# A change to a kernel

A Trainium2 kernel in raw Bass. Each change is traced through the code before it is run; then its result is given, and at the end why.

## The inputs

From the reference program:

~~~python
kernel_name = 'mk_audio_tower_d1_tok_audfeat512_r4_32d3b5'
~~~

The reference program's inputs, by name, type and shape:

~~~text
x: float32 [128, 256, 128]
L0_tok_W: float32 [1, 128]
L0_tok_b: float32 [1]
L0_attn_W_Q: float32 [128, 128]
L0_attn_W_K: float32 [128, 128]
L0_attn_W_V: float32 [128, 128]
L0_attn_W_G: float32 [128, 128]
L0_attn_W_O: float32 [128, 128]
L0_attn_gn_weight: float32 [128]
L0_attn_gn_bias: float32 [128]
L0_ffn_Wg: float32 [128, 8]
L0_ffn_W1: float32 [8, 128, 512]
L0_ffn_b1: float32 [8, 512]
L0_ffn_W2: float32 [8, 512, 128]
L0_ffn_b2: float32 [8, 128]
L0_ffn_ln_g: float32 [128]
L0_ffn_ln_b: float32 [128]
L0_ffn_out_g: float32 [128]
L0_ffn_out_b: float32 [128]
~~~

## The kernel

This version passes the check below. Parts that the changes do not touch are left out, as marked.

~~~python
from contextlib import ExitStack
import numpy as np
import concourse.bass as bass
from concourse import mybir
ALU = mybir.AluOpType
ACT = mybir.ActivationFunctionType
# ... lines 7 to 12 stand in the diff
BLOCK, TOPK = 128, 16
ROWS = B * S // BLOCK
HALVES = ROWS // P
T = S // BLOCK * TOPK
TILES = B * T // P
GT = 4
GN = GT * P
G = TILES // GT
HEADS, DH = 8, 16
# ... lines 22 to 27 stand in the diff
RING = 5
C_MASK, C_ID = 0, HEADS * P
C_PAR = C_ID + P
C_ROW8 = C_PAR + 2
# ... lines 32 to 39 stand in the diff
    s, t = p[:, None], p[None, :]
    seen = (s // T == t // T) & (t >= s)
    for h in range(HEADS):
        gamma = 1.0 - 2.0 ** (-5.0 - h)
        c[:, C_MASK + h * P:C_MASK + (h + 1) * P] = np.where(seen, gamma ** np.maximum(t - s, 0), 0.0)
    c[:, C_ID:C_ID + P] = np.eye(P)
    c[:, C_PAR] = DH ** -0.5 * (p // DH % 2 == 0)
    c[:, C_PAR + 1] = DH ** -0.5 * (p // DH % 2 == 1)
    c[:, C_ROW8:C_ROW8 + 8] = p[:, None] % 8 == np.arange(8)
# ... lines 49 to 63 stand in the diff
        def ps(name, shape):
            return ctx.enter_context(nc.psum_tensor(name, shape, F32))
        def sem(name):
            return ctx.enter_context(nc.semaphore(name))
        cst = sb("cst", [P, C_ALL])
        decay = cst[:, C_MASK:C_MASK + HEADS * P].rearrange("p (j n) -> p j n", j=4)
        ident = cst[:, C_ID:C_ID + P]
        tokw = sb("tokw", [P, D])
        tokb = sb("tokb", [P, 1])
        wq_s, wk_s, wo_s = sb("wq_s", [P, D]), sb("wk_s", [P, D]), sb("wo_s", [P, D])
        wvg = sb("wvg", [P, 2, D])
        vmean = sb("vmean", [P, HEADS])
        gnw, gnb = sb("gnw", [P, D]), sb("gnb", [P, D])
# ... lines 77 to 85 stand in the diff
        score2 = sb("score2", [P, BLOCK])
        best = sb("best", [P, TOPK])
        besti = sb("besti", [P, TOPK], U32)
# ... lines 89 to 91 left out
        hsel = sb("hsel", [P, TILES, D])
        stats = sb("stats", [P, 2, GT, 6])
        meanvar = sb("meanvar", [P, GT, 2])
        meanvar2 = sb("meanvar2", [P, GT, 2])
# ... lines 96 to 98 left out
        ln = sb("ln", [P, GT, D])
# ... lines 100 to 103 left out
        gts = sb("gts", [P, GT, D])
        retT = sb("retT", [P, GT, P])
        prob = sb("prob", [P, GT, HEADS, P])
# ... lines 107 to 111 left out
        gate = sb("gate", [P, GT, D])
        normed = sb("normed", [P, GT, D])
        normw = sb("normw", [P, GT, D])
        pre = sb("pre", [P, GT, D])
        th = sb("th", [P, GT, D])
        act_s = sb("act_s", [P, GT, D])
# ... lines 118 to 146 stand in the diff
        ps_ret, ps_a, ps_b, ps_c = bank
        s_cst, s_x0, s_w = sem("s_cst"), sem("s_tokw"), sem("s_weights")
        s_x = [sem(f"s_xchunk{i}") for i in range(RING)]
        s_score = sem("s_score")
        s_top = sem("s_top")
# ... lines 152 to 155 left out
        s_prep = sem("s_prep")
        s_b1t, s_b1 = sem("s_b1t"), sem("s_b1")
# ... lines 158 to 160 left out
        s_qc, s_kc, s_vc, s_gc = (sem(n) for n in ("s_qc", "s_kc", "s_vc", "s_gc"))
        s_sc, s_prob, s_ret, s_retc, s_tret = (sem(n) for n in ("s_sc", "s_prob", "s_ret", "s_retc", "s_tret"))
        s_sq, s_gvar, s_grs = sem("s_sq"), sem("s_gvar"), sem("s_grs")
        s_gate, s_norm, s_normw, s_pre = sem("s_gate"), sem("s_norm"), sem("s_normw"), sem("s_pre")
        s_th, s_act, s_tz, s_zT, s_wo = (sem(n) for n in ("s_th", "s_act", "s_tz", "s_zT", "s_wo"))
        s_stat2, s_rs2, s_nm2, s_xhat, s_hn2 = (sem(n) for n in ("s_stat2", "s_rs2", "s_nm2", "s_xhat", "s_hn2"))
# ... lines 167 to 176 stand in the diff
        down = [pscore[:, i].rearrange("p a b -> p (a b)") for i in range(2)]
        block = ctx.enter_context(nc.Block())
        def chunks_of(half, owner):
            return [half * NCH + k for k in range(NCH) if (k % 3 == 2 or k == 0) == bool(owner)]
        def here(p):
            return not isinstance(p, int) or 0 <= p < G
        def mix_schedule(eng, step):
            for i in range(-2, 3):
                step(i)
            with eng.Fori(3, G - 2) as i:
# ... lines 187 to 192 stand in the diff
                if c in mine:
                    eng.wait_ge(s_used, mine.index(c) + 1)
        def scored(eng, half):
            for owner, s_used in enumerate((s_score, s_scoreA)):
                eng.wait_ge(s_used, sum(len(chunks_of(h, owner)) for h in range(half + 1)))
        @block.sync
        def _(sp):
            sp.dma_start(tokw[:, :], tok_w[0].partition_broadcast(P)).then_inc(s_x0, 16)
            sp.dma_start(tokb[:, :], tok_b.partition_broadcast(P)).then_inc(s_x0, 16)
            for c in range(HALVES * NCH):
                half, k = c // NCH, c % NCH
                if c >= RING:
                    used_up(sp, c - RING)
                sp.dma_start(xring[:, c % RING, :], x_chunks[half * P:(half + 1) * P, k, :]).then_inc(s_x[c % RING], 16)
                if c == 3:
                    sp.dma_start(cst[:, :], consts).then_inc(s_cst, 16)
            sp.wait_ge(s_w0, 6)
# ... lines 210 to 224 stand in the diff
            nc.gpsimd.memset(halves[:, :], -0.5).then_inc(s_half, 1)
            pool.wait_ge(s_half, 1)
            def power(dst, base):
                return nc.gpsimd.tensor_tensor(dst, base, halves[:, 0:base.shape[1]], ALU.pow)
            def products(half):
                for c in chunks_of(half, 1):
                    pool.wait_ge(s_x[c % RING], 16 * (c // RING + 1))
                    rows = xring[:, c % RING, :].rearrange("p (t d) -> p t d", d=D)
                    nc.gpsimd.tensor_tensor(rows, rows, tokw[:, :].unsqueeze(1).to_broadcast([P, CH, D]),
                                            ALU.mult).then_inc(s_prod, 1)
            def gather(g):
                for t in range(g * GT, (g + 1) * GT):
# ... lines 237 to 242 stand in the diff
                        pool.wait_ge(s_pre, i - 1)
                    pool.wait_ge(s_gc, i)
                    nc.gpsimd.tensor_tensor(gate[:, :, :], gts[:, :, :],
                                            gnb[:, :].unsqueeze(1).to_broadcast([P, GT, D]), ALU.add).then_inc(s_gate, 1)
                if isinstance(i, int) and i == 2:
                    pool.wait_ge(s_index, 2)
                    for g in range(G // 2, G):
                        gather(g)
                if here(i - 2):
                    pool.wait_ge(s_stat2, (i - 2) * 2 + 2)
                    power(rstd2[:, :], var2[:, :]).then_inc(s_rs2, 1)
                    power(rstd3[:, :], var3[:, :]).then_inc(s_rs2, 1)
                if here(i - 1):
                    pool.wait_ge(s_gvar, i)
                    power(grstd[:, :], gvar2[:, :]).then_inc(s_grs, 1)
                    pool.wait_ge(s_norm, i)
                    nc.gpsimd.tensor_tensor(normw[:, :, :], normed[:, :, :],
# ... lines 260 to 269 stand in the diff
            for g in range(G // 2):
# ... lines 271 to 279 stand in the diff
                     (gnw[:, :], gn_w.partition_broadcast(P)), (gnb[:, :], gn_b.partition_broadcast(P)),
                     (outg[:, :], out_g.partition_broadcast(P)), (outb[:, :], out_b.partition_broadcast(P)),
                     (lng[:, :], ln_g.unsqueeze(1)), (lnb[:, :], ln_b.unsqueeze(1)),
                     (b1_rows[:, :], b1.rearrange("e (c p) -> (e c) p", p=P)), (b2_s[:, :, :], b2.unsqueeze(0))]
# ... lines 284 to 288 left out
            def sums(half):
                for c in chunks_of(half, 1):
                    act.wait_ge(s_prod, [n for h in range(HALVES) for n in chunks_of(h, 1)].index(c) + 1)
                    for t in range(CH):
                        row = xring[:, c % RING, t * D:(t + 1) * D]
# ... lines 294 to 296 left out
            def step(i):
# ... lines 298 to 320 left out
                if here(i + 1):
                    act.wait_ge(s_t1, i + 2)
                    nc.scalar.activation(lnT[:, :], ps_b[:, :], ACT.Copy).then_inc(s_lnT, 1)
                if here(i - 2):
# ... lines 325 to 330 stand in the diff
                    last.then_inc(s_xhat, 1)
                    for j in range(GT):
# ... lines 333 to 340 stand in the diff
                    nc.scalar.activation(kT[:, :], ps_b[:, :], ACT.Copy).then_inc(s_kc, 1)
                    act.wait_ge(s_q, i + 2)
                    for odd in range(2):
                        nc.scalar.activation(qeo[:, :, odd, :], ps_c[:, :].rearrange("p (t n) -> p t n", t=GT), ACT.Copy,
                                             scale=cst[:, C_PAR + odd:C_PAR + odd + 1]).then_inc(s_qc, 1)
# ... lines 346 to 348 left out
                if here(i + 2):
# ... lines 350 to 352 left out
                    for j in range(GT):
                        last = nc.scalar.activation(ln[:, j, :], hsel_g(i + 2, j), ACT.Identity,
                                                    scale=rstd1[:, j:j + 1], bias=nm1[:, j:j + 1])
# ... lines 356 to 359 left out
            sums(1)
# ... lines 361 to 376 stand in the diff
            wv_heads = wvg[:, 0, :].rearrange("p (h d) -> p h d", h=HEADS)
            nc.vector.tensor_reduce(vmean[:, :], wv_heads, AX_X, ALU.add).then_inc(s_w0, 1)
            dve.wait_ge(s_w0, 1)
            nc.vector.scalar_tensor_tensor(out=wv_heads, in0=vmean[:, :].unsqueeze(2).to_broadcast([P, HEADS, DH]),
# ... lines 381 to 388 left out
            nc.vector.tensor_tensor(b2rest2[:, :, :], b2rest[:, :, :], b2mid[:, :, :], ALU.subtract).then_inc(s_w0, 1)
            dve.wait_ge(s_w0, 5)
# ... lines 391 to 399 stand in the diff
                steps += 1
                instruction.then_inc(s_top, 1)
                dve.wait_ge(s_top, steps)
            def scores(chunks):
                for c in chunks:
                    half = c // NCH
                    dve.wait_ge(s_x[c % RING], 16 * (c // RING + 1))
                    for t in range(CH):
                        n = c % NCH * CH + t
                        row = xring[:, c % RING, t * D:(t + 1) * D]
                        last = nc.vector.tensor_tensor_reduce(
                            out=row, in0=row, in1=tokw[:, :],
                            scale=1.0, scalar=0.0, op0=ALU.mult, op1=ALU.add, accum_out=score[:, half, n:n + 1])
# ... lines 413 to 429 left out
            def statistics(stats_, meanvar_, rows):
                for j in range(GT):
                    nc.vector.bn_stats(stats_[:, j, :], rows[j])
                dve.drain()
                for j in range(GT):
                    nc.vector.bn_aggr(meanvar_[:, j, :], stats_[:, j, :])
                dve.drain()
            def hsel_g(g, j):
                return hsel[:, ds(g * GT + j, 1), :].rearrange("p a d -> p (a d)")
            def minus_mean(dst, meanvar_, rstd):
                return nc.vector.scalar_tensor_tensor(out=dst, in0=meanvar_[:, :, 0], scalar=-1.0, in1=rstd,
                                                      op0=ALU.mult, op1=ALU.mult)
# ... lines 442 to 446 left out
            def step(i):
                if here(i):
                    probs(i, 0)
                if here(i - 3):
                    dve.wait_ge(s_r, i - 2)
                    nc.vector.tensor_copy(logit[:, :, :], ps_a[:, 0:GT * E].rearrange("p (t e) -> p t e", e=E)).then_inc(s_logit, 1)
                    dve.drain()
                    for j in range(GT):
                        nc.vector.max(topg[:, j, :], logit[:, j, :])
# ... lines 456 to 464 stand in the diff
                    if i == 1:
                        select(1)
                if here(i - 2):
                    dve.wait_ge(s_wo, i - 1)
                    tiles = hsel[:, ds((i - 2) * GT, GT), :]
# ... lines 470 to 504 left out
                if here(i - 1):
                    dve.wait_ge(s_th, i)
                    nc.vector.scalar_tensor_tensor(out=act_s[:, :, :], in0=th[:, :, :], scalar=1.0, in1=pre[:, :, :],
                                                   op0=ALU.add, op1=ALU.mult).then_inc(s_act, 1)
# ... lines 509 to 514 stand in the diff
            nc.vector.tensor_scalar(esum[:, :], e2[:, :], 1.0, None, ALU.add).then_inc(s_rt, 1)
            dve.wait_ge(s_rt, 2)
# ... lines 517 to 566 stand in the diff
            pe.wait_ge(s_cst, 16)
            pe.transpose(ps_a[:, 0:E * HC], b1_rows[:, :], ident[0:E * HC, 0:E * HC]).then_inc(s_b1t, 1)
# ... lines 569 to 572 left out
            def turn(dst, src, done):
                for j in range(GT):
                    last = pe.transpose(dst[:, j * P:(j + 1) * P], src[:, j, :], ident)
# ... lines 576 to 592 left out
            def step(i):
# ... lines 594 to 604 left out
                if here(i):
# ... lines 606 to 609 left out
                    for j in range(GT):
                        last = pe.matmul(ps_a[:, j * D:(j + 1) * D], lnT[:, j * P:(j + 1) * P], wvg[:, 0, :], start=True, stop=True)
                    last.then_inc(s_v, 1)
                    if here(i - 2):
                        pe.wait_ge(s_zT, i - 1)
# ... lines 615 to 622 stand in the diff
                if here(i - 1):
# ... lines 624 to 655 left out
                if here(i - 2):
# ... lines 657 to 659 left out
                    for j in range(GT):
                        last = pe.matmul(ps_a[:, j * E:(j + 1) * E], xnTg[:, j * P:(j + 1) * P], wgate[:, :], start=True, stop=True)
# ... lines 662 to 696 stand in the diff
def kernel(**inputs):
# ... lines 698 to 700 left out
    arrays = {name: np.ascontiguousarray(inputs[name]) for name in _INS}
    arrays["consts"] = constants()
# ... lines 703 to 707 stand in the diff
~~~

## The check

Each version is built for the chip and then run in the instruction-level simulator with its race detector on. The run must end, and the outputs must be finite and agree with the reference within bounds. A version can fail by a data race, a semaphore race, a deadlock, NaN or inf, wrong values, a read of memory that it has not written, or a refusal by the build. The simulator fills memory that was never written with NaN and refuses most reads of bytes that still belong to an earlier tile.

## Change 1, to the kernel above

~~~diff
--- before.py
+++ after.py
@@ -7,6 +7,7 @@
 F32 = mybir.dt.float32
 BF16 = mybir.dt.bfloat16
 U32 = mybir.dt.uint32
+I32 = mybir.dt.int32
 AX_X = mybir.AxisListType.X
 P = 128
 B, S, D = 128, 256, 128
@@ -22,6 +23,10 @@
 E, HID = 8, 512
 HC = HID // P
 EPS = 1e-5
+REGION = TILES * P + P
+PAIRS = 2 * TILES * P
+SLOTS = 2 * TILES + E - 1
+XW = D + 2
 LOWEST = -3.4028234663852886e38
 CH = 16
 NCH = BLOCK // CH
@@ -32,8 +37,14 @@
 C_ROW16 = C_ROW8 + 8
 C_BASE = C_ROW16 + 16
 C_IOTA = C_BASE + 1
-C_HALF = C_IOTA + E
-C_ALL = C_HALF + 4
+C_REGION = C_IOTA + E
+C_PAD = C_REGION + E
+C_TOKEN = C_PAD + E
+C_TRI8 = C_TOKEN + GT
+C_TILE = C_TRI8 + E * E
+C_SLOT = C_TILE + TILES
+C_EARLIER = C_SLOT + 1
+C_ALL = C_EARLIER + P
 def constants():
     c = np.zeros((P, C_ALL), np.float32)
     p = np.arange(P)
@@ -49,15 +60,22 @@
     c[:, C_ROW16:C_ROW16 + 16] = p[:, None] // 8 == np.arange(16)
     c[:, C_BASE] = BLOCK * p
     c[:, C_IOTA:C_IOTA + E] = np.arange(E)
-    c[:, C_HALF:C_HALF + 4] = -0.5
+    c[:, C_REGION:C_REGION + E] = REGION * np.arange(E)
+    c[:, C_PAD:C_PAD + E] = REGION * np.arange(E) + s
+    c[:, C_TOKEN:C_TOKEN + GT] = 2 * (P * np.arange(GT) + s)
+    c[:, C_TRI8:C_TRI8 + E * E] = (np.arange(E)[None, :] <= np.arange(E)[:, None]).reshape(-1)
+    c[:, C_TILE:C_TILE + TILES] = P * np.arange(TILES)
+    c[:, C_SLOT] = p
+    c[:, C_EARLIER:C_EARLIER + P] = s < t
     return c
 ds = bass.ds
 SMALL = 14
 def program(nc, x, tok_w, tok_b, wq, wk, wv, wg, wo, gn_w, gn_b, ffn_wg, w1, b1, w2, b2,
-            ln_g, ln_b, out_g, out_b, consts, out):
+            ln_g, ln_b, out_g, out_b, consts, out, routed, pairs):
     x_chunks = x.rearrange("b (k c t) d -> (b k) c (t d)", c=NCH, t=CH)
     x_tokens = x.rearrange("b s d -> (b s) d")
     out_groups = out.rearrange("b t d -> (b t) d").rearrange("(g j p) d -> g p j d", j=GT, p=P)
+    pair_groups = pairs.rearrange("(g j p k) d -> g p j k d", j=GT, p=P, k=2)
     with ExitStack() as ctx:
         def sb(name, shape, dt=F32):
             return ctx.enter_context(nc.sbuf_tensor(name, shape, dt))
@@ -77,9 +95,8 @@
         outg, outb = sb("outg", [P, D]), sb("outb", [P, D])
         lng, lnb = sb("lng", [P, 1]), sb("lnb", [P, 1])
         wgate = sb("wgate", [P, E])
-        w1_s = sb("w1_s", [P, E, HID])
+        w1_s = sb("w1_s", [P, E, HID + HC])
         w2_s = sb("w2_s", [P, E, HC, D])
-        b1_s = sb("b1_s", [P, E * HC])
         b1_rows = sb("b1_rows", [E * HC, P])
         xring = sb("xring", [P, RING, CH * D])
         score = sb("score", [P, HALVES, BLOCK])
@@ -118,29 +135,54 @@
         actT = sb("actT", [P, GN])
         var2, rstd2 = sb("var2", [P, GT]), sb("rstd2", [P, GT])
         var3, rstd3 = sb("var3", [P, GT]), sb("rstd3", [P, GT])
-        var4, rstd4 = sb("var4", [P, GT]), sb("rstd4", [P, GT])
+        var4, rstd4 = sb("var4", [P, 2, GT]), sb("rstd4", [P, 2, GT])
         xnTg = sb("xnTg", [P, GN])
         topg, topig = sb("topg", [P, GT, 8]), sb("topig", [P, GT, 8], U32)
         hn2 = sb("hn2", [P, TILES, D])
         xhat = sb("xhat", [P, GT, D])
-        xnT = sb("xnT", [P, G, GN])
         logit = sb("logit", [P, GT, E])
         top12 = sb("top12", [P, TILES, 2])
-        topif = sb("topif", [P, TILES, 2])
         gap = sb("gap", [P, TILES])
         e2 = sb("e2", [P, TILES])
         esum = sb("esum", [P, TILES])
         conf12 = sb("conf12", [P, TILES, 2])
-        pick1, pick2 = sb("pick1", [P, TILES, E]), sb("pick2", [P, TILES, E])
-        conf = sb("conf", [P, TILES, E])
-        hid = xring[:, :, :].rearrange("p a b -> p (a b)")[:, 0:2 * HC * GN].rearrange("p (a c n) -> p a c n", a=2, c=HC)
+        topf = sb("topf", [P, 2, GT])
+        pick = sb("pick", [P, 2, GT, E])
+        chosen = sb("chosen", [P, GT, E], BF16)
+        chosen_sum = sb("chosen_sum", [P, E])
+        before = sb("before", [P, E], BF16)
+        earlier, ones = sb("earlier", [P, P], BF16), sb("ones", [P, P], BF16)
+        rank = sb("rank", [P, GT, E])
+        rank_pick = sb("rank_pick", [P, 2, GT, E])
+        posf = sb("posf", [P, 2, GT])
+        pos = sb("pos", [P, 2 * GT], U32)
+        xrow = sb("xrow", [P, 2, GT, XW])
+        zrow = sb("zrow", [P, XW])
+        count = sb("count", [P, E])
+        padpos = sb("padpos", [P, E], U32)
+        reached, ntiles = sb("reached", [P, E, TILES]), sb("ntiles", [P, E])
+        tri, ends = sb("tri", [P, E, E]), sb("ends", [P, E])
+        passed, jump, jumps = sb("passed", [P, E]), sb("jump", [P, E]), sb("jumps", [P, E])
+        slot_row, slot_e, slot_in = sb("slot_row", [P, 1]), sb("slot_e", [P, 1]), sb("slot_in", [P, 1])
+        slot_cols = sb("slot_cols", [P, 2])
+        table = sb("table", [1, 2 * P], I32)
+        xin = sb("xin", [P, 4, XW])
+        ids, dest = sb("ids", [P, 4, 2], U32), sb("dest", [P, 4], U32)
+        xT = sb("xT", [P, 2, P])
+        w1_now = sb("w1_now", [P, 2, HID + HC])
+        hid = sb("hid", [P, 2, HC, P])
+        yslot = sb("yslot", [P, 4, D])
+        ypair = xring[:, :, :].rearrange("p a b -> p (a b)")[:, 0:G * GT * 2 * D].rearrange(
+            "p (g t k d) -> p g t k d", g=G, t=GT, k=2)
         b2hi, b2mid, b2lo = sb("b2hi", [1, E, D], BF16), sb("b2mid", [1, E, D], BF16), sb("b2lo", [1, E, D], BF16)
         b2rest, b2rest2, b2_s = (hn2[0:1, n * E:(n + 1) * E, :] for n in range(3))
         b2_parts = sb("b2_parts", [3, E, D], BF16)
         ones3 = sb("ones3", [3, P], BF16)
-        acc, y, yw = ln, act_s, xhat
-        yo = sb("yo", [P, 2, GT, D])
-        meanvar3 = sb("meanvar3", [P, GT, 2])
+        acc1 = [th, gts]
+        acc, y, yw = [ln, normed], [act_s, pre], [normw, gate]
+        nm4 = sb("nm4", [P, 2, GT])
+        yo = prob[:, 0].rearrange("p (a t) d -> p a t d", a=2)
+        meanvar3 = [meanvar, meanvar2]
         stats3 = sb("stats3", [P, GT, 6])
         bank = [ps(f"bank{i}", [P, 512]) for i in range(4)]
         pscore = ps("pscore", [P, 4, 2, 2 * P])
@@ -167,10 +209,17 @@
         s_t3, s_xnT, s_r, s_logit, s_tc = (sem(n) for n in ("s_t3", "s_xnT", "s_r", "s_logit", "s_tc"))
         s_rt = sem("s_router")
         s_e2 = sem("s_e2")
-        s_conft, s_confT = sem("s_conft"), sem("s_confT")
-        s_up, s_hid, s_down, s_acc = sem("s_up"), sem("s_hid"), sem("s_down"), sem("s_acc")
-        s_b2 = sem("s_b2")
-        s_y, s_stat3, s_rs3, s_fin = sem("s_y"), sem("s_stat3"), sem("s_rs3"), sem("s_fin")
+        s_pick, s_rank, s_rankc, s_pos, s_row = (sem(n) for n in ("s_pick", "s_rank", "s_rankc", "s_pos", "s_row"))
+        s_scat, s_zrow, s_pad = sem("s_scattered"), sem("s_zero_rows"), sem("s_padded")
+        s_cnt, s_slot, s_tab, s_tabT = sem("s_counts"), sem("s_slot"), sem("s_table"), sem("s_tableT")
+        s_xin = [sem(f"s_xin{u}") for u in range(4)]
+        s_pairs = [sem(f"s_pairs{u}") for u in range(4)]
+        s_ids, s_dest = sem("s_ids"), sem("s_dest")
+        s_xt, s_xTc, s_w1, s_up, s_hid, s_down, s_y = (sem(n) for n in ("s_xt", "s_xTc", "s_w1", "s_up", "s_hid", "s_down", "s_y"))
+        s_load = [sem("s_load0"), sem("s_load1")]
+        s_acc1, s_acc, s_stat3, s_rs4, s_nm4, s_norm4, s_mul4, s_fin = (sem(n) for n in (
+            "s_acc1", "s_acc", "s_stat3", "s_rs4", "s_nm4", "s_norm4", "s_mul4", "s_fin"))
+        s_hb = sem("s_hb")
         s_out = [sem("s_out0"), sem("s_out1")]
         s_half, s_w0, s_parts = sem("s_half"), sem("s_w0"), sem("s_parts")
         s_wbig = sem("s_wbig")
@@ -187,6 +236,20 @@
                 step(i)
             for i in range(G - 2, G + 3):
                 step(i)
+        def repeat(eng, step, count, unroll):
+            last = (count - 1) // unroll
+            for u in range(unroll):
+                step(0, u)
+            with eng.Fori(1, last) as i:
+                for u in range(unroll):
+                    step(i, u)
+            for u in range(count - last * unroll):
+                step(last, u)
+        def exists(n, count):
+            return not isinstance(n, int) or 0 <= n < count
+        def ahead(i, u, by, unroll):
+            i, u = i + (u + by) // unroll, (u + by) % unroll
+            return i * unroll + u, i, u
         def used_up(eng, c):
             for owner, s_used in enumerate((s_score, s_scoreA)):
                 mine = [n for h in range(HALVES) for n in chunks_of(h, owner)]
@@ -210,15 +273,34 @@
             for n, part in enumerate((b2hi, b2mid, b2lo)):
                 sp.dma_start(b2_parts[n:n + 1, :, :], part[:, :, :]).then_inc(s_parts, 16)
             for e in range(E):
-                sp.dma_start(w1_s[:, e, :], w1[e]).then_inc(s_wbig, 16)
+                sp.dma_start(w1_s[:, e, 0:HID], w1[e]).then_inc(s_wbig, 16)
                 sp.dma_start(w2_s[:, e, :, :], w2[e].rearrange("(c p) d -> p c d", p=P)).then_inc(s_wbig, 16)
-            with sp.Fori(0, G // 2) as i:
-                for odd in range(2):
-                    g = i * 2 + odd
-                    sp.wait_ge(s_fin, (g + 1) * (GT + 3))
-                    sp.dma_start(out_groups[g], yo[:, odd, :, :]).then_inc(s_out[odd], 16)
+            sp.wait_ge(s_zrow, 2)
+            sp.dma_start(routed[E * REGION:E * REGION + P, :], zrow[:, :]).then_inc(s_pad, 16)
+            sp.wait_ge(s_tabT, 1)
+            sp.wait_ge(s_scat, 16 * 2 * TILES)
+            sp.wait_ge(s_pad, 16 * (E + 1))
+            def load_slot(i, u):
+                s = i * 4 + u
+                row = sp.value_load(table[0:1, ds(s, 1)], min_val=0, max_val=E * REGION)
+                if exists(s - 4, SLOTS):
+                    sp.wait_ge(s_xt, s - 3)
+                    sp.wait_ge(s_ids, s - 3)
+                sp.dma_start(xin[:, u, :], routed[ds(row, P), :]).then_inc(s_xin[u], 16)
+            repeat(sp, load_slot, SLOTS, 4)
+            for u in range(4):
+                sp.wait_ge(s_pairs[u], 16 * len(range(u, SLOTS, 4)))
+            for g in range(G):
+                if g >= 2:
+                    sp.wait_ge(s_load[g % 2], 16 * (g // 2))
+                sp.dma_start(ypair[:, g, :, :, :], pair_groups[g]).then_inc(s_load[g % 2], 16)
+            def store(i, odd):
+                g = i * 2 + odd
+                sp.wait_ge(s_fin, g + 1)
+                sp.dma_start(out_groups[g], yo[:, odd, :, :]).then_inc(s_out[odd], 16)
+            repeat(sp, store, G, 2)
             for odd in range(2):
-                sp.wait_ge(s_out[odd], 16 * (G // 2) + 1)
+                sp.wait_ge(s_out[odd], 16 * (G // 2))
         @block.gpsimd
         def _(pool):
             nc.gpsimd.memset(vpad[:, :, :, :], 0.0).then_inc(s_zero, 1)
@@ -237,6 +319,12 @@
                     nc.gpsimd.indirect_dma_start(
                         out=hsel[:, t, :], out_offset=None, in_=x_tokens,
                         in_offset=bass.IndirectOffsetOnAxis(ap=index[:, t:t + 1], axis=0)).then_inc(s_gather[g], 16)
+            def scatter(choice):
+                for t in range(GT):
+                    n = choice * GT + t
+                    nc.gpsimd.indirect_dma_start(
+                        out=routed, out_offset=bass.IndirectOffsetOnAxis(ap=pos[:, n:n + 1], axis=0),
+                        in_=xrow[:, choice, t, :], in_offset=None).then_inc(s_scat, 16)
             def step(i):
                 if here(i - 1):
                     if here(i - 2):
@@ -260,10 +348,17 @@
                                             gnw[:, :].unsqueeze(1).to_broadcast([P, GT, D]), ALU.mult).then_inc(s_normw, 1)
                     pool.wait_ge(s_normw, i)
                     pool.wait_ge(s_gate, i)
+                    if here(i - 3):
+                        pool.wait_ge(s_pos, i - 2)
                     nc.gpsimd.tensor_tensor(pre[:, :, :], normw[:, :, :], gate[:, :, :], ALU.add).then_inc(s_pre, 1)
                 if here(i + 2):
                     pool.wait_ge(s_stat1, i + 3)
                     power(rstd1[:, :], var1[:, :]).then_inc(s_rs1, 1)
+                if here(i - 3):
+                    if not here(i - 1):
+                        pool.wait_ge(s_pos, i - 2)
+                    scatter(0)
+                    scatter(1)
             pool.wait_ge(s_x0, 32)
             products(0)
             pool.wait_ge(s_index, 1)
@@ -271,9 +366,33 @@
                 gather(g)
             products(1)
             mix_schedule(pool, step)
-            with pool.Fori(0, G) as g:
+            pool.wait_ge(s_zrow, 2)
+            pool.wait_ge(s_cnt, 2)
+            for e in range(E):
+                nc.gpsimd.indirect_dma_start(
+                    out=routed, out_offset=bass.IndirectOffsetOnAxis(ap=padpos[:, e:e + 1], axis=0),
+                    in_=zrow[:, :], in_offset=None).then_inc(s_pad, 16)
+            def scatter_slot(i, u):
+                s = i * 4 + u
+                pool.wait_ge(s_ids, s + 1)
+                pool.wait_ge(s_y, s + 1)
+                nc.gpsimd.tensor_tensor(dest[:, u:u + 1], ids[:, u, 0:1], ids[:, u, 1:2], ALU.add).then_inc(s_dest, 1)
+                pool.drain()
+                nc.gpsimd.indirect_dma_start(
+                    out=pairs, out_offset=bass.IndirectOffsetOnAxis(ap=dest[:, u:u + 1], axis=0),
+                    in_=yslot[:, u, :], in_offset=None,
+                    bounds_check=PAIRS - 1, oob_is_err=False).then_inc(s_pairs[u], 16)
+            repeat(pool, scatter_slot, SLOTS, 4)
+            def finish(i, odd):
+                g = i * 2 + odd
                 pool.wait_ge(s_stat3, g + 1)
-                power(rstd4[:, :], var4[:, :]).then_inc(s_rs3, 1)
+                power(rstd4[:, odd, :], var4[:, odd, :]).then_inc(s_rs4, 1)
+                pool.wait_ge(s_norm4, g + 1)
+                if exists(g - 2, G):
+                    pool.wait_ge(s_fin, g - 1)
+                nc.gpsimd.tensor_tensor(yw[odd][:, :, :], y[odd][:, :, :], outg[:, :].unsqueeze(1).to_broadcast([P, GT, D]),
+                                        ALU.mult).then_inc(s_mul4, 1)
+            repeat(pool, finish, G, 2)
         @block.scalar
         def _(act):
             small = [(wq_s[:, :], wq), (wk_s[:, :], wk), (wo_s[:, :], wo), (wvg[:, 0, :], wv), (wvg[:, 1, :], wg), (wgate[:, :], ffn_wg),
@@ -325,6 +444,7 @@
                     act.wait_ge(s_nm2, (i - 2) * 2 + 2)
                     if here(i - 3):
                         act.wait_ge(s_t3, i - 2)
+                        act.wait_ge(s_row, i - 2)
                     for j in range(GT):
                         last = nc.scalar.activation(xhat[:, j, :], hsel_g(i - 2, j), ACT.Identity,
                                                     scale=rstd3[:, j:j + 1], bias=nm3[:, j:j + 1])
@@ -333,8 +453,7 @@
                         nc.scalar.activation(hn2[:, ds((i - 2) * GT + j, 1), :].rearrange("p a d -> p (a d)"), hsel_g(i - 2, j),
                                              ACT.Identity, scale=rstd2[:, j:j + 1], bias=nm2[:, j:j + 1]).then_inc(s_hn2, 1)
                     act.wait_ge(s_t3, i - 1)
-                    nc.scalar.activation(xnTg[:, :], ps_c[:, :], ACT.Identity, scale=lng[:, 0:1], bias=lnb[:, 0:1])
-                    nc.scalar.activation(xnT[:, ds(i - 2, 1), :].rearrange("p a n -> p (a n)"), ps_c[:, :], ACT.Identity,
+                    nc.scalar.activation(xnTg[:, :], ps_c[:, :], ACT.Identity,
                                          scale=lng[:, 0:1], bias=lnb[:, 0:1]).then_inc(s_xnT, 1)
                 if here(i + 1):
                     act.wait_ge(s_k, i + 2)
@@ -361,16 +480,40 @@
             mix_schedule(act, step)
             act.wait_ge(s_rt, 1)
             nc.scalar.activation(e2[:, :], gap[:, :], ACT.Exp).then_inc(s_e2, 1)
-            act.wait_ge(s_b1, 1)
-            with act.Fori(0, G) as g:
-                for e in range(E):
-                    for c in range(HC):
-                        n = e * HC + c
-                        act.wait_ge(s_up, g * (E * HC) + n + 1)
-                        if n >= 2 * HC and c == 0:
-                            act.wait_ge(s_down, g * E + e - 1)
-                        nc.scalar.activation(hid[:, e % 2, c, :], bank[n % 4][:, :], ACT.Gelu_apprx_tanh,
-                                             bias=b1_s[:, n:n + 1]).then_inc(s_hid, 1)
+            def xT_out(n, u):
+                act.wait_ge(s_xt, n + 1)
+                if exists(n - 2, SLOTS):
+                    act.wait_ge(s_up, n - 1)
+                nc.scalar.activation(xT[:, u % 2, :], bank[u % 2][:, 0:P], ACT.Identity,
+                                     scale=lng[:, 0:1], bias=lnb[:, 0:1]).then_inc(s_xTc, 1)
+            def hidden(n, u):
+                act.wait_ge(s_up, n + 1)
+                if exists(n - 2, SLOTS):
+                    act.wait_ge(s_down, n - 1)
+                for c in range(HC):
+                    nc.scalar.activation(hid[:, u % 2, c, :], bank[2 + u % 2][:, c * P:(c + 1) * P], ACT.Gelu_apprx_tanh,
+                                         bias=w1_now[:, u % 2, HID + c:HID + c + 1]).then_inc(s_hid, 1)
+            def slot(i, u):
+                n, _, v = ahead(i, u, 2, 4)
+                if exists(n, SLOTS):
+                    xT_out(n, v)
+                n, _, v = ahead(i, u, 1, 4)
+                if exists(n, SLOTS):
+                    hidden(n, v)
+            xT_out(0, 0)
+            xT_out(1, 1)
+            hidden(0, 0)
+            repeat(act, slot, SLOTS, 4)
+            def finish(i, odd):
+                g = i * 2 + odd
+                act.wait_ge(s_nm4, g + 1)
+                if exists(g - 2, G):
+                    act.wait_ge(s_mul4, g - 1)
+                for j in range(GT):
+                    last = nc.scalar.activation(y[odd][:, j, :], acc[odd][:, j, :], ACT.Identity,
+                                                scale=rstd4[:, odd, j:j + 1], bias=nm4[:, odd, j:j + 1])
+                last.then_inc(s_norm4, 1)
+            repeat(act, finish, G, 2)
         @block.vector
         def _(dve):
             dve.wait_ge(s_w, 16 * SMALL)
@@ -391,9 +534,18 @@
             nc.vector.tensor_copy(b2lo[:, :, :], b2rest2[:, :, :]).then_inc(s_w0, 1)
             nc.vector.memset(ones3[:, :], 1.0).then_inc(s_prep, 1)
             dve.wait_ge(s_b1t, 1)
-            nc.vector.tensor_copy(b1_s[:, :], ps_a[:, 0:E * HC]).then_inc(s_b1, 1)
+            nc.vector.tensor_copy(w1_s[:, :, HID:HID + HC], ps_a[:, 0:E * HC].rearrange("p (e c) -> p e c", c=HC)).then_inc(s_b1, 1)
+            nc.vector.memset(ones[:, :], 1.0)
+            nc.vector.memset(before[:, :], 0.0)
+            nc.vector.memset(zrow[:, 0:D], 0.0).then_inc(s_zrow, 1)
+            nc.vector.memset(zrow[:, D:XW], float(PAIRS)).then_inc(s_zrow, 1)
+            for choice in range(2):
+                nc.vector.memset(xrow[:, choice, :, D + 1], float(choice))
             dve.wait_ge(s_x0, 32)
             dve.wait_ge(s_cst, 16)
+            nc.vector.tensor_copy(earlier[:, :], cst[:, C_EARLIER:C_EARLIER + P]).then_inc(s_prep, 1)
+            nc.vector.tensor_scalar(xrow[:, :, :, D], cst[:, C_TOKEN:C_TOKEN + GT].unsqueeze(1).to_broadcast([P, 2, GT]),
+                                    -2.0 * GN, None, ALU.add)
             steps = 0
             def chain(instruction):
                 nonlocal steps
@@ -456,9 +608,34 @@
                     dve.drain()
                     for j in range(GT):
                         nc.vector.max_index(topig[:, j, :], topg[:, j, :], logit[:, j, :])
-                    nc.vector.tensor_copy(top12[:, ds((i - 3) * GT, GT), :], topg[:, :, 0:2])
-                    dve.drain()
-                    nc.vector.tensor_copy(topif[:, ds((i - 3) * GT, GT), :], topig[:, :, 0:2]).then_inc(s_tc, 1)
+                    nc.vector.tensor_copy(top12[:, ds((i - 3) * GT, GT), :], topg[:, :, 0:2]).then_inc(s_tc, 1)
+                    dve.drain()
+                    nc.vector.tensor_copy(topf[:, :, :], topig[:, :, 0:2].rearrange("p t k -> p k t"))
+                    dve.drain()
+                    nc.vector.tensor_tensor(pick[:, :, :, :].rearrange("p k t e -> p (k t) e"),
+                                            cst[:, C_IOTA:C_IOTA + E].unsqueeze(1).to_broadcast([P, 2 * GT, E]),
+                                            topf[:, :, :].rearrange("p k t -> p (k t)").unsqueeze(2).to_broadcast([P, 2 * GT, E]),
+                                            ALU.is_equal)
+                    dve.drain()
+                    nc.vector.tensor_tensor(chosen[:, :, :], pick[:, 0], pick[:, 1], ALU.add).then_inc(s_pick, 1)
+                    if here(i - 4):
+                        dve.wait_ge(s_scat, (i - 3) * 2 * GT * 16)
+                    nc.vector.tensor_copy(xrow[:, :, :, 0:D], xhat[:, :, :].unsqueeze(1).to_broadcast([P, 2, GT, D])).then_inc(s_row, 1)
+                    nc.vector.tensor_scalar(xrow[:, :, :, D], xrow[:, :, :, D], 2.0 * GN, None, ALU.add)
+                    dve.drain()
+                    nc.vector.tensor_reduce(chosen_sum[:, :], chosen[:, :, :].rearrange("p t e -> p e t"), AX_X, ALU.add)
+                    dve.wait_ge(s_rank, i - 2)
+                    nc.vector.tensor_tensor(rank[:, :, :], ps_c[:, 0:GT * E].rearrange("p (t e) -> p t e", e=E),
+                                            cst[:, C_REGION:C_REGION + E].unsqueeze(1).to_broadcast([P, GT, E]),
+                                            ALU.add).then_inc(s_rankc, 1)
+                    nc.vector.tensor_tensor(before[:, :], before[:, :], chosen_sum[:, :], ALU.add).then_inc(s_rankc, 1)
+                    dve.drain()
+                    nc.vector.tensor_tensor(rank_pick[:, :, :, :], pick[:, :, :, :],
+                                            rank[:, :, :].unsqueeze(1).to_broadcast([P, 2, GT, E]), ALU.mult)
+                    dve.drain()
+                    nc.vector.tensor_reduce(posf[:, :, :], rank_pick[:, :, :, :], AX_X, ALU.add)
+                    dve.drain()
+                    nc.vector.tensor_copy(pos[:, :], posf[:, :, :].rearrange("p k t -> p (k t)")).then_inc(s_pos, 1)
                 if isinstance(i, int) and i in (0, 1):
                     mine = chunks_of(1, 0)
                     scores(mine[:3] if i == 0 else mine[3:])
@@ -509,6 +686,34 @@
             scores(chunks_of(0, 0))
             select(0)
             mix_schedule(dve, step)
+            done = 0
+            def seq(instruction):
+                nonlocal done
+                done += 1
+                instruction.then_inc(s_slot, 1)
+                dve.wait_ge(s_slot, done)
+            dve.wait_ge(s_cnt, 1)
+            seq(nc.vector.tensor_copy(count[:, :], ps_b[:, 0:E]))
+            nc.vector.tensor_tensor(padpos[:, :], count[:, :], cst[:, C_PAD:C_PAD + E], ALU.add).then_inc(s_cnt, 1)
+            seq(nc.vector.tensor_tensor(reached[:, :, :], count[:, :].unsqueeze(2).to_broadcast([P, E, TILES]),
+                                        cst[:, C_TILE:C_TILE + TILES].unsqueeze(1).to_broadcast([P, E, TILES]), ALU.is_gt))
+            seq(nc.vector.tensor_reduce(ntiles[:, :], reached[:, :, :], AX_X, ALU.add))
+            seq(nc.vector.tensor_tensor(tri[:, :, :], ntiles[:, :].unsqueeze(1).to_broadcast([P, E, E]),
+                                        cst[:, C_TRI8:C_TRI8 + E * E].rearrange("p (a b) -> p a b", b=E), ALU.mult))
+            seq(nc.vector.tensor_reduce(ends[:, :], tri[:, :, :], AX_X, ALU.add))
+            seq(nc.vector.tensor_scalar(passed[:, :], ends[:, :], cst[:, C_SLOT:C_SLOT + 1], None, ALU.is_le))
+            seq(nc.vector.tensor_scalar(jump[:, :], ntiles[:, :], -float(P), float(REGION), ALU.mult, ALU.add))
+            seq(nc.vector.tensor_tensor(jumps[:, :], jump[:, :], passed[:, :], ALU.mult))
+            seq(nc.vector.tensor_reduce(slot_row[:, :], jumps[:, 0:E - 1], AX_X, ALU.add))
+            seq(nc.vector.tensor_reduce(slot_e[:, :], passed[:, 0:E - 1], AX_X, ALU.add))
+            seq(nc.vector.tensor_scalar(slot_row[:, :], slot_row[:, :], cst[:, C_BASE:C_BASE + 1], -float(E * REGION),
+                                        ALU.add, ALU.add))
+            seq(nc.vector.tensor_scalar(slot_in[:, :], passed[:, E - 1:E], -1.0, 1.0, ALU.mult, ALU.add))
+            seq(nc.vector.tensor_tensor(slot_row[:, :], slot_row[:, :], slot_in[:, :], ALU.mult))
+            nc.vector.tensor_scalar(slot_cols[:, 0:1], slot_row[:, :], float(E * REGION), None, ALU.add).then_inc(s_tab, 1)
+            nc.vector.tensor_copy(slot_cols[:, 1:2], slot_e[:, :]).then_inc(s_tab, 1)
+            dve.wait_ge(s_tab, 3)
+            nc.vector.tensor_copy(table[:, :], ps_c[0:1, 0:2 * P]).then_inc(s_tabT, 1)
             dve.wait_ge(s_tc, G)
             nc.vector.tensor_tensor(gap[:, :], top12[:, :, 1], top12[:, :, 0], ALU.subtract).then_inc(s_rt, 1)
             dve.wait_ge(s_e2, 1)
@@ -517,50 +722,67 @@
             nc.vector.reciprocal(conf12[:, :, 0], esum[:, :]).then_inc(s_rt, 1)
             dve.wait_ge(s_rt, 3)
             nc.vector.tensor_tensor(conf12[:, :, 1], conf12[:, :, 0], e2[:, :], ALU.mult).then_inc(s_rt, 1)
-            iota = cst[:, C_IOTA:C_IOTA + E].unsqueeze(1).to_broadcast([P, TILES, E])
-            for k, pick in enumerate((pick1, pick2)):
-                nc.vector.tensor_tensor(pick[:, :, :], iota, topif[:, :, k:k + 1].to_broadcast([P, TILES, E]),
-                                        ALU.is_equal).then_inc(s_rt, 1)
-            dve.wait_ge(s_rt, 6)
-            for k, pick in enumerate((pick1, pick2)):
-                nc.vector.tensor_tensor(pick[:, :, :], pick[:, :, :], conf12[:, :, k:k + 1].to_broadcast([P, TILES, E]),
-                                        ALU.mult).then_inc(s_rt, 1)
-            dve.wait_ge(s_rt, 8)
-            nc.vector.tensor_tensor(conf[:, :, :], pick1[:, :, :], pick2[:, :, :], ALU.add).then_inc(s_acc, 1)
-            dve.wait_ge(s_acc, 1)
+            dve.wait_ge(s_rt, 4)
             dve.wait_ge(s_hn2, TILES)
-            for odd in range(2):
-                dve.sem_inc(s_out[odd], 1)
-            with dve.Fori(0, G // 2) as i:
-                for odd in range(2):
-                    g = i * 2 + odd
-                    for e in range(E):
-                        dve.wait_ge(s_down, g * E + e + 1)
-                        for j in range(GT):
-                            scale = conf[:, ds(g * GT + j, 1), e:e + 1].rearrange("p a b -> p (a b)")
-                            before = hn2[:, ds(g * GT + j, 1), :].rearrange("p a d -> p (a d)") if e == 0 else acc[:, j, :]
-                            if e:
-                                dve.wait_ge(s_acc, g * (E * GT) + (e - 1) * GT + j + 2)
-                            nc.vector.scalar_tensor_tensor(out=acc[:, j, :], in0=down[e % 2][:, j * D:(j + 1) * D],
-                                                           scalar=scale, in1=before,
-                                                           op0=ALU.mult, op1=ALU.add).then_inc(s_acc, 1)
-                    dve.wait_ge(s_acc, (g + 1) * (E * GT) + 1)
-                    statistics(stats3, meanvar3, [acc[:, j, :] for j in range(GT)])
-                    nc.vector.tensor_scalar(var4[:, :], meanvar3[:, :, 1], EPS, None, ALU.add).then_inc(s_stat3, 1)
-                    dve.wait_ge(s_rs3, g + 1)
+            for g in range(G):
+                tiles = hsel[:, g * GT:(g + 1) * GT, :]
+                nc.vector.tensor_tensor(tiles, tiles, outb[:, :].unsqueeze(1).to_broadcast([P, GT, D]),
+                                        ALU.add).then_inc(s_hb, 1)
+            dve.wait_ge(s_hb, G)
+            def first_weights(n, u):
+                e = dve.value_load(table[0:1, ds(n + P, 1)], min_val=0, max_val=E - 1)
+                nc.vector.tensor_copy(w1_now[:, u % 2, :], w1_s[:, ds(e, 1), :].rearrange("p a b -> p (a b)")).then_inc(s_w1, 1)
+            def slot(i, u):
+                s = i * 4 + u
+                if exists(s - 4, SLOTS):
+                    dve.wait_ge(s_dest, s - 3)
+                n, _, v = ahead(i, u, 2, 4)
+                if exists(n, SLOTS):
+                    dve.wait_ge(s_hid, (s + 1) * HC)
+                dve.wait_ge(s_xin[u], (i + 1) * 16)
+                nc.vector.tensor_copy(ids[:, u, :], xin[:, u, D:XW]).then_inc(s_ids, 1)
+                if exists(n, SLOTS):
+                    first_weights(n, v)
+                dve.wait_ge(s_down, s + 1)
+                if exists(s - 4, SLOTS):
+                    dve.wait_ge(s_pairs[u], i * 16)
+                nc.vector.tensor_copy(yslot[:, u, :], down[u % 2][:, 0:D]).then_inc(s_y, 1)
+            first_weights(0, 0)
+            first_weights(1, 1)
+            repeat(dve, slot, SLOTS, 4)
+            def sum_up(n, i, odd):
+                dve.wait_ge(s_load[odd], (i + 1) * 16)
+                if exists(n - 2, G):
+                    dve.wait_ge(s_norm4, n - 1)
+                for k, (src, dst) in enumerate(((None, acc1[odd]), (acc1[odd], acc[odd]))):
                     for j in range(GT):
-                        nc.vector.tensor_scalar(y[:, j, :], acc[:, j, :], meanvar3[:, j, 0:1], rstd4[:, j:j + 1],
-                                                ALU.subtract, ALU.mult).then_inc(s_fin, 1)
-                    dve.wait_ge(s_fin, g * (GT + 3) + GT)
-                    nc.vector.tensor_tensor(yw[:, :, :], y[:, :, :], outg[:, :].unsqueeze(1).to_broadcast([P, GT, D]),
-                                            ALU.mult).then_inc(s_fin, 1)
-                    dve.wait_ge(s_fin, g * (GT + 3) + GT + 1)
-                    nc.vector.tensor_tensor(y[:, :, :], yw[:, :, :], outb[:, :].unsqueeze(1).to_broadcast([P, GT, D]),
-                                            ALU.add).then_inc(s_fin, 1)
-                    dve.wait_ge(s_fin, g * (GT + 3) + GT + 2)
-                    dve.wait_ge(s_out[odd], i * 16 + 1)
-                    nc.vector.tensor_tensor(yo[:, odd, :, :], y[:, :, :], hsel[:, ds(g * GT, GT), :],
-                                            ALU.add).then_inc(s_fin, 1)
+                        tile = n * GT + j
+                        before_ = src[:, j, :] if k else hn2[:, ds(tile, 1), :].rearrange("p a d -> p (a d)")
+                        nc.vector.scalar_tensor_tensor(
+                            out=dst[:, j, :], in0=ypair[:, ds(n, 1), j, k, :].rearrange("p a d -> p (a d)"),
+                            scalar=conf12[:, ds(tile, 1), k:k + 1].rearrange("p a b -> p (a b)"), in1=before_,
+                            op0=ALU.mult, op1=ALU.add)
+                    dve.drain()
+            def spread_of(n, odd):
+                statistics(stats3, meanvar3[odd], [acc[odd][:, j, :] for j in range(GT)])
+                nc.vector.tensor_scalar(var4[:, odd, :], meanvar3[odd][:, :, 1], EPS, None, ALU.add).then_inc(s_stat3, 1)
+            def finish(i, odd):
+                g = i * 2 + odd
+                n, ni, v = ahead(i, odd, 1, 2)
+                if exists(n, G):
+                    sum_up(n, ni, v)
+                dve.wait_ge(s_rs4, g + 1)
+                minus_mean(nm4[:, odd, :], meanvar3[odd], rstd4[:, odd, :]).then_inc(s_nm4, 1)
+                if exists(n, G):
+                    spread_of(n, v)
+                dve.wait_ge(s_mul4, g + 1)
+                if exists(g - 2, G):
+                    dve.wait_ge(s_out[odd], i * 16)
+                nc.vector.tensor_tensor(yo[:, odd, :, :], yw[odd][:, :, :], hsel[:, ds(g * GT, GT), :],
+                                        ALU.add).then_inc(s_fin, 1)
+            sum_up(0, 0, 0)
+            spread_of(0, 0)
+            repeat(dve, finish, G, 2)
         @block.tensor
         def _(pe):
             pe.wait_ge(s_w, 16 * SMALL)
@@ -615,8 +837,23 @@
                     for j in range(GT):
                         last = pe.matmul(ps_b[:, j * D:(j + 1) * D], lnT[:, j * P:(j + 1) * P], wvg[:, 1, :], start=True, stop=True)
                     last.then_inc(s_g, 1)
+                if here(i - 3):
+                    pe.wait_ge(s_pick, i - 2)
+                    if here(i + 0):
+                        pe.wait_ge(s_qc, i * 2 + 2)
+                    if here(i - 4):
+                        pe.wait_ge(s_rankc, (i - 3) * 2)
+                    seen = ps_c[:, 0:GT * E].rearrange("p (t e) -> p t e", e=E)
+                    pe.matmul(seen, earlier[:, :], chosen[:, :, :], start=True, stop=False)
+                    for t in range(GT - 1):
+                        pe.matmul(seen[:, t + 1:GT, :], ones[:, :], chosen[:, t:t + 1, :].to_broadcast([P, GT - 1 - t, E]),
+                                  start=False, stop=False)
+                    pe.matmul(seen, ones[:, :], before[:, :].unsqueeze(1).to_broadcast([P, GT, E]),
+                              start=False, stop=True).then_inc(s_rank, 1)
                 if here(i - 2):
                     pe.wait_ge(s_zT, i - 1)
+                    if here(i - 3):
+                        pe.wait_ge(s_rankc, (i - 2) * 2)
                     for j in range(GT):
                         last = pe.matmul(ps_c[:, j * D:(j + 1) * D], actT[:, j * P:(j + 1) * P], wo_s[:, :], start=True, stop=True)
                     last.then_inc(s_wo, 1)
@@ -662,35 +899,55 @@
                     last.then_inc(s_r, 1)
             index_turn(0)
             pe.wait_ge(s_b1, 1)
-            pe.wait_ge(s_prep, 3)
+            pe.wait_ge(s_prep, 4)
             pe.wait_ge(s_index, 1)
             mix_schedule(pe, step)
-            pe.wait_ge(s_logit, G)
+            pe.wait_ge(s_rankc, 2 * G)
+            pe.matmul(ps_b[:, 0:E], ones[:, :], before[:, :], start=True, stop=True).then_inc(s_cnt, 1)
+            pe.wait_ge(s_tab, 2)
+            for k in range(2):
+                last = pe.matmul(ps_c[0:1, k * P:(k + 1) * P], slot_cols[:, k:k + 1], ident, start=True, stop=True)
+            last.then_inc(s_tab, 1)
             pe.wait_ge(s_wbig, 16 * 2 * E)
             pe.wait_ge(s_parts, 48)
-            with pe.Fori(0, G) as g:
-                def up(e):
-                    for c in range(HC):
-                        n = e * HC + c
-                        if n >= 4:
-                            pe.wait_ge(s_hid, g * (E * HC) + n - 3)
-                        pe.matmul(bank[n % 4][:, :], w1_s[:, e, c * P:(c + 1) * P],
-                                  xnT[:, ds(g, 1), :].rearrange("p a n -> p (a n)"), start=True, stop=True).then_inc(s_up, 1)
-                def lower(e):
-                    pe.wait_ge(s_hid, g * (E * HC) + (e + 1) * HC)
-                    pe.wait_ge(s_acc, g * (E * GT) + max(e - 1, 0) * GT + 1)
-                    for j in range(GT):
-                        dst = down[e % 2][:, j * D:(j + 1) * D]
-                        pe.matmul(dst, ones3[:, :], b2_parts[:, e, :], start=True, stop=False)
-                        for c in range(HC):
-                            last = pe.matmul(dst, hid[:, e % 2, c, j * P:(j + 1) * P], w2_s[:, e, c, :],
-                                             start=False, stop=(c == HC - 1))
-                    last.then_inc(s_down, 1)
-                up(0)
-                for e in range(E):
-                    if e + 1 < E:
-                        up(e + 1)
-                    lower(e)
+            pe.wait_ge(s_tabT, 1)
+            def turn_slot(n, i, u):
+                pe.wait_ge(s_xin[u], (i + 1) * 16)
+                if exists(n - 2, SLOTS):
+                    pe.wait_ge(s_xTc, n - 1)
+                pe.transpose(bank[u % 2][:, 0:P], xin[:, u, 0:D], ident).then_inc(s_xt, 1)
+            def up(n, u):
+                pe.wait_ge(s_xTc, n + 1)
+                pe.wait_ge(s_w1, n + 1)
+                if exists(n - 2, SLOTS):
+                    pe.wait_ge(s_hid, (n - 1) * HC)
+                for c in range(HC):
+                    last = pe.matmul(bank[2 + u % 2][:, c * P:(c + 1) * P], w1_now[:, u % 2, c * P:(c + 1) * P], xT[:, u % 2, :],
+                                     start=True, stop=True)
+                last.then_inc(s_up, 1)
+            def lower(n, u):
+                e = pe.value_load(table[0:1, ds(n + P, 1)], min_val=0, max_val=E - 1)
+                pe.wait_ge(s_hid, (n + 1) * HC)
+                if exists(n - 2, SLOTS):
+                    pe.wait_ge(s_y, n - 1)
+                dst = down[u % 2][:, 0:D]
+                pe.matmul(dst, ones3[:, :], b2_parts[:, ds(e, 1), :].rearrange("p a d -> p (a d)"), start=True, stop=False)
+                for c in range(HC):
+                    last = pe.matmul(dst, hid[:, u % 2, c, :], w2_s[:, ds(e, 1), c, :].rearrange("p a d -> p (a d)"),
+                                     start=False, stop=(c == HC - 1))
+                last.then_inc(s_down, 1)
+            def slot(i, u):
+                n, ni, v = ahead(i, u, 2, 4)
+                if exists(n, SLOTS):
+                    turn_slot(n, ni, v)
+                n, ni, v = ahead(i, u, 1, 4)
+                if exists(n, SLOTS):
+                    up(n, v)
+                lower(i * 4 + u, u)
+            turn_slot(0, 0, 0)
+            turn_slot(1, 0, 1)
+            up(0, 0)
+            repeat(pe, slot, SLOTS, 4)
 _INS = ["x", "L0_tok_W", "L0_tok_b", "L0_attn_W_Q", "L0_attn_W_K", "L0_attn_W_V", "L0_attn_W_G", "L0_attn_W_O",
         "L0_attn_gn_weight", "L0_attn_gn_bias", "L0_ffn_Wg", "L0_ffn_W1", "L0_ffn_b1", "L0_ffn_W2", "L0_ffn_b2",
         "L0_ffn_ln_g", "L0_ffn_ln_b", "L0_ffn_out_g", "L0_ffn_out_b"]
@@ -703,5 +960,7 @@
     args = [nc.dram_tensor(name, a.shape, mybir.dt.from_np(a.dtype), kind="ExternalInput").ap()
             for name, a in arrays.items()]
     out = nc.dram_tensor("out", (B, T, D), F32, kind="ExternalOutput").ap()
-    program(nc, *args, out)
+    routed = nc.dram_tensor("routed", (E * REGION + P, XW), F32, kind="Internal").ap()
+    pairs = nc.dram_tensor("pairs", (PAIRS, D), F32, kind="Internal").ap()
+    program(nc, *args, out, routed, pairs)
     return run_bass_kernel_spmd(nc, [arrays], core_ids=[0]).results[0]["out"]
~~~

### Trace

1. The diff, hunk by hunk.
 - Constants: `REGION` = 32·128+128 = 4224, `PAIRS` = 8192, `SLOTS` = 71, `XW` = 130; new constant columns; DRAM `routed` and `pairs`.
 - Buffers: `w1_s` widened to 516 columns with b1 behind it; `b1_s`, `xnT`, `conf`, `pick1`, `pick2` and the old `yo` removed; `xrow`, `xin`, `w1_now`, `hid`, `yslot`, `table` and others added; `ypair` aliases `xring`, `yo` aliases `prob`, and `acc`, `y`, `yw` and `meanvar3` alias mixing buffers.
 - Semaphores: router, slot and finish sets are new.
 - Helpers: `repeat`, `exists`, `ahead`.
 - SP: slot loads, pair loads, stores.
 - Pool: scatters in `step`, pad scatters, slot scatters, finish.
 - ACT: `s_row` wait, `xT_out`, `hidden`, finish.
 - DVE: ranks in `step`, slot table, `first_weights`, `slot`, `sum_up`, finish.
 - PE: rank matmuls in `ps_c`, count, table, slot pipeline.

2. Space and shapes. Added per partition: about 4128 (`w1_now`) + 4096 (`hid`) + 4160 (`xrow`) + 2080 (`xin`) + 2048 (`yslot`) plus roughly 6 KB of small ones. Removed: 16384 (`xnT`) + 4096 (`yo`) + 3072 (`pick1`, `pick2`, `conf`). Growth is near zero. `ypair` needs 8·4·2·128 = 8192 floats of the 10240 in `xring`. `prob[:, 0]` is [P, 8, 128], which splits into a=2, t=4. All fit.

3. Loop edges. `mix_schedule` gives i = -2..2, then a loop over 3, 4, 5, then 6..10. Inside the loop `here(i - 4)` is true even at i=3, where the group is -1. There `dve.wait_ge(s_scat, (i - 3) * 2 * GT * 16)` waits for 0, and `s_rankc` for 0, so both are met at once. At i=10 group 7 is handled. For `repeat` with 71 slots and unroll 4: last = 17, so the trips are 0, 1..16, then 3 slots of trip 17: 4+64+3 = 71. Look-ahead at the tail uses integers, and n=71 is dropped by `exists`. In the dynamic trips `exists` is true and n reaches at most 16·4+5 = 69. Closed.

4. Does the rank matmul overwrite `ps_c` too early? It waits for `s_pick` and `s_qc >= 2i+2`, so q of groups 0..i has left the bank; for i ≥ 8 there is no new q. The following `wo` matmul waits `s_rankc >= (i-2)*2`, which covers group i-3's read. Other parts of the PE step are left out. For rank itself, one `start=True` matmul covers all 32 columns and the others accumulate on it, which matches the zero-region rule of the Trainium skill's PSUM page. Values are 0/1 and small counts: `before` per partition is at most 32, exact in bf16. Closed on the printed lines.

5. Scatter counts. Each group issues 8 scatters of 16, so 128 per group; DVE at step i waits for (i-3)·128, exactly everything issued by then, because the next scatter needs `s_pos`. SP's `16 * 2 * TILES` = 1024 = 8·128. Full totals only, so no ambiguous partial count. `s_pad` totals 16·9 = 144, which SP waits for. Pad rows carry 8192 twice, so `dest` = 16384 exceeds `PAIRS - 1` and is dropped. The sum of ids is a uint32 add on GpSimd, which the Trainium skill's GPSIMD page gives as exact. Closed.

6. DVE neighbours in the rank block. The lines are
 `nc.vector.tensor_reduce(chosen_sum[:, :], ...)`
 `dve.wait_ge(s_rank, i - 2)`
 the `rank` add
 `nc.vector.tensor_tensor(before[:, :], before[:, :], chosen_sum[:, :], ALU.add)`.
 Is the read of `chosen_sum` ordered after its write? No drain stands between them, and the reduce carries no increment. `s_rank` is raised by PE after `s_pick`, which DVE raised before the reduce, so it does not cover it. The Trainium skill's VectorE page says a same-engine read-after-write needs a semaphore, though it measured that one intervening op removes the stale read. The rank add is such an op, so on silicon the values probably hold; a detector may still object. The removed expert loop waited `s_acc` between updates of one `acc` tile with three other ops in between. This stands as a possible race.

7. Slot weights, a moved read. Who writes `w1_s` before DVE reads it? Columns 0:512 come from SP: `sp.dma_start(w1_s[:, e, 0:HID], w1[e]).then_inc(s_wbig, 16)`. Columns 512:516 come from DVE itself. The old kernel read `w1_s` only on PE, which waits `pe.wait_ge(s_wbig, 16 * 2 * E)`. The new reader is DVE: `nc.vector.tensor_copy(w1_now[:, u % 2, :], w1_s[:, ds(e, 1), :]...)`, called first as `first_weights(0, 0)` and `first_weights(1, 1)` ahead of the loop.

8. Is there a transitive path to `s_wbig` for those two calls? DVE's waits since the mixing schedule are `s_cnt` 1, its own `s_slot`, `s_tab` 3, `s_tc`, `s_e2`, `s_rt`, `s_hn2` and `s_hb`.
 - `s_cnt` 1 and the third `s_tab` come from PE matmuls placed before `pe.wait_ge(s_wbig, ...)`.
 - `s_e2` and `s_hn2` come from ACT, which has no printed wait on weight DMAs of this set.
 - `s_slot`, `s_rt`, `s_tc` and `s_hb` are DVE's own.
 - SP issues the weight DMAs and then waits `s_zrow`; its later increments are on `s_xin`, which DVE has not waited for at that point. The Trainium skill's DMA page says two DMAs on one queue are not ordered in completion, only the full semaphore count shows the data landed.
 Some DVE lines are left out, but they are unchanged, from a version in which no printed DVE line reads these weights. On the printed lines the read of `w1_s` for n=0 and n=1 is ordered by nothing against the weight DMA. Later n are covered by chance: `dve.wait_ge(s_hid, (s + 1) * HC)` follows PE work past its wait.

9. Correction check: could the DMA time make it harmless? The weights load early, during the mixing phase, so values would probably be right and no NaN appears. The detector judges ordering rather than arrival, so timing does not close it.

10. Remaining places. `w2_s` and `b2_parts` are read only by PE after its waits. `hid` two-deep: ACT waits `s_down >= n-1`; PE `up` waits `s_hid >= (n-1)*4`. `xin` four-deep: SP waits `s_xt` and `s_ids` for s-4. `yslot` waits `s_pairs[u] >= 16 i`, the full count for that slot. In `finish`, `yo` waits `s_out[odd]`, `yw` waits `s_fin`, `y` waits `s_mul4`. `sum_up` drains after each choice. For progress, slot 0: PE `lower` needs `s_hid`, ACT needs `s_up`, PE `up` needs `s_w1`, and DVE raises that before its loop. No cycle appears.

11. Weighing. The unguarded DVE read of `w1_s` exists on every schedule and would be met as an unordered DMA write and engine read in SBUF. The `chosen_sum` read comes earlier in time and would be of the same kind if the detector treats VectorE as pipelined. No build refusal, hang or wrong index was found. The forecast is a data race.

Verdict before the run: it fails with a data race (chance of passing: 10 in 100).

### Result

The version failed with a data race.

~~~text
RaceCondition: Single-core race (core 0)
READ(chosen_sum) without proper synchronization with prior op WRITE(chosen_sum) which is DVE instruction #457, but this READ is only synchronized with DVE instructions through #456.
Prior Instruction I-1944 : DVE TensorReduce out=[dt.float32@chosen_sum_set:[[8, 128], [1, 8]]] in=[dt.bfloat16@chosen_set:[[32, 128], [1, 8], [8, 4]]] op=AluOpType.add axis=AxisListType.X 
Current Instruction I-1947 : DVE TensorTensor out=[dt.bfloat16@before_set:[[8, 128], [1, 8]]] in=[dt.bfloat16@before_set:[[8, 128], [1, 8]], dt.float32@chosen_sum_set:[[8, 128], [1, 8]]] op=AluOpType.add  update:S[s_rankc]++1
~~~

## Trying a fix

Step 6 found this: DVE instruction #457 is I-1944, the reduce into `chosen_sum`; I-1947, the `before` add, is ordered only through #456. A drain after the reduce supplies the order. Step 8's unguarded `w1_s` read is mended too, by a DVE wait for the full `s_wbig`.

~~~diff
--- before.py
+++ after.py
@@ -625,4 +625,5 @@
                     dve.drain()
                     nc.vector.tensor_reduce(chosen_sum[:, :], chosen[:, :, :].rearrange("p t e -> p e t"), AX_X, ALU.add)
+                    dve.drain()
                     dve.wait_ge(s_rank, i - 2)
                     nc.vector.tensor_tensor(rank[:, :, :], ps_c[:, 0:GT * E].rearrange("p (t e) -> p t e", e=E),
@@ -748,4 +749,5 @@
                     dve.wait_ge(s_pairs[u], i * 16)
                 nc.vector.tensor_copy(yslot[:, u, :], down[u % 2][:, 0:D]).then_inc(s_y, 1)
+            dve.wait_ge(s_wbig, 16 * 2 * E)
             first_weights(0, 0)
             first_weights(1, 1)
~~~

The drain ends the reduce before the `before` add reads its sums, on every trip. The wait for 256 on `s_wbig` covers all sixteen weight DMAs before the first copy into `w1_now`. SP issues those DMAs after `s_w0` reaches 6, long before DVE arrives there, so no cycle is added, and no buffer or count changes. The remaining risk is an untested later stage: the scatters into `routed` and `pairs`, or the aliased finish buffers. Chance of passing: 71 in 100.

The patched version stopped with an error in the simulator.

~~~text
RuntimeError: Attempt to update semaphore #177 s_padded in software dma but it must start at 0 and instead its value is 16
~~~

### A second try, on top of the first

The first fault is gone: no race is reported, and a second fault that it hid now shows. The message says that `s_padded`, held in `s_pad`, stands at 16 when a software DMA first updates it, and must start at 0. SP sends the tail rows of `routed` from `zrow` and adds 16 to `s_pad` by a hardware-path DMA. Pool's eight pad scatters, on the software path, then use the same `s_pad`, after waiting for `s_zrow` and `s_cnt`. The Trainium skill's DMA page asks for a dedicated semaphore at 0 at first DMA use. The SP DMA therefore needs its own semaphore, leaving `s_pad` to Pool, and the 144 that SP awaits splits into 16 and 128. `s_scat` and `s_pairs` are raised by Pool alone on the printed lines.

~~~diff
--- before.py
+++ after.py
@@ -212,4 +212,5 @@
         s_pick, s_rank, s_rankc, s_pos, s_row = (sem(n) for n in ("s_pick", "s_rank", "s_rankc", "s_pos", "s_row"))
         s_scat, s_zrow, s_pad = sem("s_scattered"), sem("s_zero_rows"), sem("s_padded")
+        s_tail = sem("s_tail_rows")
         s_cnt, s_slot, s_tab, s_tabT = sem("s_counts"), sem("s_slot"), sem("s_table"), sem("s_tableT")
         s_xin = [sem(f"s_xin{u}") for u in range(4)]
@@ -277,8 +278,9 @@
                 sp.dma_start(w2_s[:, e, :, :], w2[e].rearrange("(c p) d -> p c d", p=P)).then_inc(s_wbig, 16)
             sp.wait_ge(s_zrow, 2)
-            sp.dma_start(routed[E * REGION:E * REGION + P, :], zrow[:, :]).then_inc(s_pad, 16)
+            sp.dma_start(routed[E * REGION:E * REGION + P, :], zrow[:, :]).then_inc(s_tail, 16)
             sp.wait_ge(s_tabT, 1)
             sp.wait_ge(s_scat, 16 * 2 * TILES)
-            sp.wait_ge(s_pad, 16 * (E + 1))
+            sp.wait_ge(s_pad, 16 * E)
+            sp.wait_ge(s_tail, 16)
             def load_slot(i, u):
                 s = i * 4 + u
~~~

Pool's first pad scatter now finds `s_pad` at 0, and eight scatters bring it to 128, the count that SP awaits. The tail rows bring `s_tail` to 16, so SP still waits for all nine writes before its slot loads. One semaphore more should fit. The slot pipeline, the table-driven loads, the bounded scatters into `pairs` and the aliased finish buffers have not been shown to run, and a third fault may lie there. Chance of passing: 72 in 100.

The patched version passed the check.

The pass confirms the three mends together; it was not run on a chip. The first try's run no longer reported the `chosen_sum` race, and the second stopped the semaphore refusal. No run tested the `s_wbig` wait alone, nor the first try's "long before DVE arrives there", which the printed lines do not show. The patch cures the faults and keeps the change.

## Why change 1 failed

The rule that decides the first fault comes from the message and agrees with the Trainium skill's VectorE page: program order does not make a same-engine read-after-write safe. Before the change there was no `chosen_sum`; the printed expert loop guarded its chain on `acc` with `s_acc` waits.

Harm on a chip is unclear. The same page measured that one intervening DVE op removes the stale read, and the `rank` add is such an op. It still reports that AWS's compiler requires a semaphore.

The second fault follows the DMA page's rule of a dedicated semaphore that is 0 at first DMA use. The simulator enforced it for Pool's software DMAs. `s_pad` and both its users came with the change.

The trace in hindsight. Step 6 found the exact pair and its missing drain. Step 11, however, led with the `w1_s` read and kept `chosen_sum` conditional: "if the detector treats VectorE as pipelined". The first run settles that doubt: the detector does object, and this was the pair reported.

Step 5 closed `s_pad` by its total of 144, a right sum. It did not ask which DMA paths raise the semaphore; the first try's run shows that sharing it was a fault, hidden by the race. Step 8 has one detail wrong: after its `s_zrow` wait SP increments `s_pad` before `s_xin`. DVE waits on neither at that point, so the conclusion of step 8 stands.

No run reported the `w1_s` fault of steps 7 and 8, and the patched version closes it with the wait for 256. That the fault would have failed alone is likely, not run. Step 8 leaned partly on left-out DVE lines and said so.

To carry over. When DVE ops are added in a chain, check each read of a DVE result for a drain or a semaphore wait that covers the writer; a wait on another engine covers only that engine's own work and what it had waited for. When DMAs share a semaphore, check which path raises it as well as the total.
